# Filler matmuls on TensorE during the attention prologue, and a new order of the TensorE steps within a beat

A Trainium2 kernel in raw Bass, reviewed for correctness before it was run.

## The reference

~~~python
import numpy as np
import jax
import jax.numpy as jnp
def _softmax(x, axis=-1):
    return jax.nn.softmax(x, axis=axis)
def _gelu(x):
    return jax.nn.gelu(x, approximate=True)
def _silu(x):
    return jax.nn.silu(x)
def _sigmoid(x):
    return jax.nn.sigmoid(x)
def _layernorm(x, axis=-1, eps=1e-05):
    m = jnp.mean(x, axis=axis, keepdims=True)
    v = jnp.var(x, axis=axis, keepdims=True)
    return (x - m) / jnp.sqrt(v + eps)
def _scatter_add(tgt, idx, src, axis=0):
    return tgt.at[idx].add(src)
def _segment_sum(src, seg, n):
    return jax.ops.segment_sum(src, seg, n)
kernel_name = 'mk_cond_resid_d1_seqx_r8_c0465b'
def setup_inputs(seed: int=0):
    np.random.seed(seed)
    _w = jnp.asarray
    def _rec_inputs():
        import jax
        import jax.numpy as jnp
        _rk = jax.random.key(seed)
        x = 7.22e-05 + 1 * jax.random.normal(jax.random.fold_in(_rk, 1), (32, 128, 128), jnp.float32)
        _lenS = 128 - jax.random.randint(jax.random.fold_in(_rk, 7), (32,), 0, max(1, 128 // 4) + 1, jnp.int32)
        _lenS2 = 128 - jax.random.randint(jax.random.fold_in(_rk, 8), (32,), 0, max(1, 128 // 4) + 1, jnp.int32)
        cond_256 = 0.000887014 + 1.03683 * jax.random.normal(jax.random.fold_in(_rk, 11), (32, 32), jnp.float32)
        return (x, cond_256)
    x, cond_256 = _rec_inputs()
    def _L0_cond_setup():
        import jax, jax.numpy as jnp
        import numpy as np
        D_MODEL = 128
        D_T = 32
        N_HEADS = 16
        HIDDEN = 4 * D_MODEL
        EPS = 1e-06
        def _tc_rmsnorm(x, t, gw, gb, bw, bb):
            g = (t @ gw.T + gb)[:, None, :]
            b = (t @ bw.T + bb)[:, None, :]
            inv_rms = jax.lax.rsqrt(jnp.mean(x * x, axis=-1, keepdims=True) + EPS)
            return g * x * inv_rms + b
        def _attention(x, Wq, Wk, Wv, Wo):
            B, L, D = x.shape
            H = N_HEADS
            dh = D // H
            scale = np.sqrt(dh).astype(np.float32)
            q = (x @ Wq.T).reshape(B, L, H, dh)
            k = (x @ Wk.T).reshape(B, L, H, dh)
            v = (x @ Wv.T).reshape(B, L, H, dh)
            attn = jnp.einsum('blhd,bmhd->bhlm', q, k) / scale
            p = jax.nn.softmax(attn, axis=-1)
            o = jnp.einsum('bhlm,bmhd->blhd', p, v).reshape(B, L, D)
            return o @ Wo.T
        def _swiglu(x, gate_w, hid_w, out_w):
            return jax.nn.silu(x @ gate_w.T) * (x @ hid_w.T) @ out_w.T
        key = jax.random.key(seed)
        ks = jax.random.split(key, 20)
        B, L = (8, 128)
        s_d = 1.0 / np.sqrt(D_MODEL)
        s_t = 1.0 / np.sqrt(D_T)
        s_h = 1.0 / np.sqrt(HIDDEN)
        return {'x': jax.random.normal(ks[0], (B, L, D_MODEL), jnp.float32), 't': jax.random.normal(ks[1], (B, D_T), jnp.float32), 'Wq': jax.random.normal(ks[2], (D_MODEL, D_MODEL), jnp.float32) * s_d, 'Wk': jax.random.normal(ks[3], (D_MODEL, D_MODEL), jnp.float32) * s_d, 'Wv': jax.random.normal(ks[4], (D_MODEL, D_MODEL), jnp.float32) * s_d, 'Wo': jax.random.normal(ks[5], (D_MODEL, D_MODEL), jnp.float32) * s_d, 'g1w': jax.random.normal(ks[6], (D_MODEL, D_T), jnp.float32) * s_t, 'g1b': jnp.ones((D_MODEL,), jnp.float32), 'b1w': jax.random.normal(ks[7], (D_MODEL, D_T), jnp.float32) * s_t, 'b1b': jnp.zeros((D_MODEL,), jnp.float32), 'g2w': jax.random.normal(ks[8], (D_MODEL, D_T), jnp.float32) * s_t, 'g2b': jnp.ones((D_MODEL,), jnp.float32), 'b2w': jax.random.normal(ks[9], (D_MODEL, D_T), jnp.float32) * s_t, 'b2b': jnp.zeros((D_MODEL,), jnp.float32), 'gate_w': jax.random.normal(ks[10], (HIDDEN, D_MODEL), jnp.float32) * s_d, 'hid_w': jax.random.normal(ks[11], (HIDDEN, D_MODEL), jnp.float32) * s_d, 'out_w': jax.random.normal(ks[12], (D_MODEL, HIDDEN), jnp.float32) * s_h}
    _L0_cond_all = _L0_cond_setup()
    _L0_cond_in = {k: v for k, v in _L0_cond_all.items() if k in ('Wq', 'Wk', 'Wv', 'Wo', 'g1w', 'g1b', 'b1w', 'b1b', 'g2w', 'g2b', 'b2w', 'b2b', 'gate_w', 'hid_w', 'out_w')}
    del _L0_cond_all
    return {'x': x, 'cond_256': cond_256, 'L0_cond_Wq': _L0_cond_in['Wq'], 'L0_cond_Wk': _L0_cond_in['Wk'], 'L0_cond_Wv': _L0_cond_in['Wv'], 'L0_cond_Wo': _L0_cond_in['Wo'], 'L0_cond_g1w': _L0_cond_in['g1w'], 'L0_cond_g1b': _L0_cond_in['g1b'], 'L0_cond_b1w': _L0_cond_in['b1w'], 'L0_cond_b1b': _L0_cond_in['b1b'], 'L0_cond_g2w': _L0_cond_in['g2w'], 'L0_cond_g2b': _L0_cond_in['g2b'], 'L0_cond_b2w': _L0_cond_in['b2w'], 'L0_cond_b2b': _L0_cond_in['b2b'], 'L0_cond_gate_w': _L0_cond_in['gate_w'], 'L0_cond_hid_w': _L0_cond_in['hid_w'], 'L0_cond_out_w': _L0_cond_in['out_w']}
def reference(x, cond_256, L0_cond_Wq, L0_cond_Wk, L0_cond_Wv, L0_cond_Wo, L0_cond_g1w, L0_cond_g1b, L0_cond_b1w, L0_cond_b1b, L0_cond_g2w, L0_cond_g2b, L0_cond_b2w, L0_cond_b2b, L0_cond_gate_w, L0_cond_hid_w, L0_cond_out_w):
    import jax
    import jax.numpy as jnp
    def _L0_cond_ref(x, t, Wq, Wk, Wv, Wo, g1w, g1b, b1w, b1b, g2w, g2b, b2w, b2b, gate_w, hid_w, out_w):
        import jax, jax.numpy as jnp
        import numpy as np
        D_MODEL = 128
        D_T = 32
        N_HEADS = 16
        HIDDEN = 4 * D_MODEL
        EPS = 1e-06
        def _tc_rmsnorm(x, t, gw, gb, bw, bb):
            g = (t @ gw.T + gb)[:, None, :]
            b = (t @ bw.T + bb)[:, None, :]
            inv_rms = jax.lax.rsqrt(jnp.mean(x * x, axis=-1, keepdims=True) + EPS)
            return g * x * inv_rms + b
        def _attention(x, Wq, Wk, Wv, Wo):
            B, L, D = x.shape
            H = N_HEADS
            dh = D // H
            scale = np.sqrt(dh).astype(np.float32)
            q = (x @ Wq.T).reshape(B, L, H, dh)
            k = (x @ Wk.T).reshape(B, L, H, dh)
            v = (x @ Wv.T).reshape(B, L, H, dh)
            attn = jnp.einsum('blhd,bmhd->bhlm', q, k) / scale
            p = jax.nn.softmax(attn, axis=-1)
            o = jnp.einsum('bhlm,bmhd->blhd', p, v).reshape(B, L, D)
            return o @ Wo.T
        def _swiglu(x, gate_w, hid_w, out_w):
            return jax.nn.silu(x @ gate_w.T) * (x @ hid_w.T) @ out_w.T
        x = x + _attention(_tc_rmsnorm(x, t, g1w, g1b, b1w, b1b), Wq, Wk, Wv, Wo)
        return x + _swiglu(_tc_rmsnorm(x, t, g2w, g2b, b2w, b2b), gate_w, hid_w, out_w)
    x = x + _L0_cond_ref(x, cond_256, L0_cond_Wq, L0_cond_Wk, L0_cond_Wv, L0_cond_Wo, L0_cond_g1w, L0_cond_g1b, L0_cond_b1w, L0_cond_b1b, L0_cond_g2w, L0_cond_g2b, L0_cond_b2w, L0_cond_b2b, L0_cond_gate_w, L0_cond_hid_w, L0_cond_out_w)
    return x
_drawn_inputs = setup_inputs
def setup_inputs(seed=0):
    import zlib
    import numpy as np
    out = dict(_drawn_inputs(seed))
    spreads = {'L0_cond_g1b': (1.0, 0.2),
     'L0_cond_b1b': (0.0, 0.1),
     'L0_cond_g2b': (1.0, 0.2),
     'L0_cond_b2b': (0.0, 0.1)}
    factors = {}
    for name, (base, spread) in spreads.items():
        noise = np.random.default_rng([zlib.crc32(name.encode()), seed]).standard_normal(out[name].shape)
        drawn = base * np.exp(spread * noise) if base else spread * noise
        out[name] = jnp.asarray(drawn.astype(out[name].dtype))
    for name, factor in factors.items():
        out[name] = (out[name] * factor).astype(out[name].dtype)
    return out
~~~

## The kernel before

This version passed the check below.

Parts that the change does not touch are left out, as marked.

~~~python
from contextlib import ExitStack
import concourse.bass as bass
from concourse import mybir
ALU = mybir.AluOpType
ACT = mybir.ActivationFunctionType
AX = mybir.AxisListType
F32 = mybir.dt.float32
F32R = mybir.dt.float32r
BF16 = mybir.dt.bfloat16
EPS = 1e-6
def bass_cond_transformer_block(
    nc: bass.Bass,
    x: bass.AP,
    cond: bass.AP,
    mod_w: bass.AP,
    mod_b: bass.AP,
    attn_w: bass.AP,
    ffn_in_w: bass.AP,
    ffn_out_w: bass.AP,
    out: bass.AP,
):
    L, B, D = x.shape
    DT = cond.shape[0]
    H = 16
    DH = D // H
    HC = ffn_out_w.shape[1]
    NB = 4
    G = B // NB
    W = NB * L
    HALVES = 2
    HH = H // HALVES
    HQ = 4
    BEATS = 2 * NB
    BW = HALVES * HQ * L
    WIN = 2
    PB = NB // WIN
    PW = PB * L
    PIECES = WIN * HC
    VW = 32
    VROW = HH * VW + DH
    DEN = HALVES * DH
    PARTS = 3
    Q_PART = [0, 0, 0, 1, 1, 2]
    K_PART = [0, 1, 2, 0, 1, 0]
    NBUF = 3
    PBUF = 3
    HALF_ROWS = 64
    RAW_ROWS = 62
    SHIFT = RAW_ROWS
    STK = 16 * 2 * len(Q_PART)
    SCALE = float(DH) ** -0.5
    assert D == 128 and L == 128 and W == 512 and B % (2 * NB) == 0 and H * DH == D and HC == 4
    MEAN, XT1, HI1 = -28, -27, -20
    VALUE, KEY, QUERY = -11, -19, -18
    STACK = -17
    RAW, MAXT = -11, -3
    PV = 1
    OT, TR2, NORM, TRO, WO, X1, INV2, XT2, HI2, RESID = 2, 2, 2, 3, 3, 4, 5, 6, 7, 6
    FFN, OUT, FINAL = 10, 15, 17
    LAST = BEATS * (G - 1) + FINAL + HC
    SPREAD = BEATS * (G - 1) + MAXT + 1 - FFN
    ctx = ExitStack()
    with ctx:
        def sb(name, shape, dt=F32):
            return ctx.enter_context(nc.sbuf_tensor(name, shape, dt))
        def bank(name, width=512):
            return ctx.enter_context(nc.psum_tensor(name, [128, width], F32))
        def sem(name):
            return ctx.enter_context(nc.semaphore(name))
# ... lines 70 to 74 left out
        ffn_out_s = sb("ffn_out_s", [128, HC, D])
        qk_hi = sb("qk_hi", [D, 2, D], F32R)
        qk_lo = sb("qk_lo", [D, 2, D], F32R)
        ffn_hi = sb("ffn_hi", [D, 2, HC * 128], F32R)
        ffn_lo = sb("ffn_lo", [D, 2, HC * 128], F32R)
# ... lines 80 to 120 left out
        raw = bank("raw", BW)
        pv = bank("pv")
        tok = bank("tok")
        ffn = bank("ffn")
# ... lines 125 to 197 left out
                                     parts[:, g % 2, part, :]).then_inc(s_stack[buf(g)], 16)
            def shift_row(g, i, ready):
                sp.wait_ge(ready, g + 1)
                sp.dma_start(qs[buf(g)][SHIFT + i::HALF_ROWS, :, :].rearrange("p h w -> p (h w)"),
                             shift[:, i, :]).then_inc(s_shiftrow[buf(g)], 16)
            def store(g, w):
                sp.wait_ge(s_fin, WIN * g + w + 1)
                sp.dma_start(out.rearrange("l b d -> l (b d)")[:, window_cols(g, w)],
                             x_s[:, window_cols(g, w)]).then_inc(s_out, 16)
            def stack(g):
                if g >= NBUF:
                    sp.wait_ge(s_score, BEATS * (g - NBUF + 1))
                else:
                    sp.wait_ge(s_zeroq[g], 1)
                    sp.wait_ge(s_zerok[g], 1)
                    sp.wait_ge(s_ones, 1)
                    for i in range(2):
                        sp.dma_start(ks[g][SHIFT + i::HALF_ROWS, :, :].rearrange("p h w -> p (h w)"),
                                     ones[:]).then_inc(s_onerows[g], 16)
                stack_rows(g, ks, kp, K_PART, 0, s_khi)
                stack_rows(g, qs, qp, Q_PART, 0, s_qhi)
                stack_rows(g, ks, kp, K_PART, 1, s_kmid)
                stack_rows(g, ks, kp, K_PART, 2, s_klo)
                if g > 0:
                    stack_rows(g, qs, qp, Q_PART, 1, s_qmid)
                stack_rows(g, qs, qp, Q_PART, 2, s_qlo)
            x_cols = x.rearrange("l b d -> l (b d)")
            sp.dma_start(x_s[:, 0:W], x_cols[:, 0:W]).then_inc(s_x[0], 16)
            sp.dma_start(mod_b_s[:], mod_b).then_inc(s_modb, 16)
            sp.dma_start(attn_w_s[:], attn_w).then_inc(s_attnw, 16)
            sp.dma_start(x_s[:, W:2 * W], x_cols[:, W:2 * W]).then_inc(s_x[1], 16)
            sp.dma_start(ffn_in_s[:], ffn_in_w).then_inc(s_ffnin, 16)
            sp.dma_start(ffn_out_s[:], ffn_out_w).then_inc(s_ffnout, 16)
            sp.dma_start(x_s[:, 2 * W:], x_cols[:, 2 * W:]).then_inc(s_xrest, 16)
            stack(0)
            stack(1)
            shift_row(0, 0, s_shi)
            shift_row(0, 1, s_slo)
            for T in range(LAST + 1):
                for g, w in due(T, FINAL, WIN, HC):
                    store(g, w)
                for g, _ in due(T, MAXT, since=1):
                    shift_row(g, 0, s_shi)
                    shift_row(g, 1, s_slo)
                for g, _ in due(T, STACK, since=2, floor=QUERY + 2 * BEATS + 5):
                    stack(g)
            sp.wait_ge(s_out, 16 * WIN * G)
        @block.tensor
        def _(pe):
            def split_product(dst, w_hi, w_lo, v_hi, v_lo):
                pe.matmul(dst, w_hi, v_hi, start=True, stop=False)
                pe.matmul(dst, w_hi, v_lo, start=False, stop=False)
                return pe.matmul(dst, w_lo, v_hi, start=False, stop=True)
            def a_transpose(g, b, T=None):
                pe.wait_ge(s_xs1, g + 1)
                if T is not None:
                    if scores_in(T) is not None:
                        pe.wait_ge(s_exp, T + 1)
                elif early(g, b):
                    pe.wait_ge(s_xn1, NB * g + b)
                elif NB * g + b > 1:
                    pe.wait_ge(s_xn1, NB * g + b - 1)
                pe.transpose(xt1_dst(g, b), xs1[:, g % 2, b, :], ident[:]).then_inc(s_xt1, 1)
            def a_values(g):
                pe.wait_ge(s_xn1, NB * (g + 1))
                if g == 0:
                    pe.wait_ge(s_attnw, 16)
                    pe.wait_ge(s_krest, 1)
                else:
                    pe.wait_ge(s_qrest, max(g + 1, 3))
                if g > 3:
                    pe.wait_ge(s_fin, WIN * (g - 3))
                for b in range(NB):
                    mm = pe.matmul(proj[:, b * L:(b + 1) * L], xn1[:, g % 3, b, :], attn_w_s[:, 2, :],
                                   start=True, stop=True)
                mm.then_inc(s_v, 1)
            def a_key(g):
                pe.wait_ge(s_lo1, 2 * (g + 1))
                if g == 0:
                    pe.wait_ge(s_wlo, 1)
                elif g == 1:
                    pe.wait_ge(s_qrest, 1)
                else:
                    pe.wait_ge(s_qrest, g)
                    pe.wait_ge(s_va, g if g > 2 else 1)
                split_product(key_dst(g)[:], qk_hi[:, 1, :], qk_lo[:, 1, :], xn1_hi[:], xn1_lo[:]).then_inc(s_k, 1)
            def a_query(g):
                if g == 1:
                    pe.wait_ge(s_va, 1)
                elif g > 1:
                    pe.wait_ge(s_krest, g + 1)
                split_product(query_dst(g)[:], qk_hi[:, 0, :], qk_lo[:, 0, :], xn1_hi[:], xn1_lo[:]).then_inc(s_q, 1)
            def b_raw(g, t):
                if t == 0:
                    pe.wait_ge(s_stack[buf(g)], stacked(g))
                if g == 0:
                    if t == 1:
                        pe.wait_ge(s_xn1, 2 * NB)
                    if t >= 2:
                        pe.wait_ge(s_max, t - 1)
                else:
                    pe.wait_ge(s_max, BEATS * g + t)
                for j in range(HQ):
                    for e in range(HALVES):
                        h8 = HQ * (t % 2) + j
                        mm = pe.matmul(raw_dst(g, t)[:, pair_cols(e, j)],
                                       qs[buf(g)][tile_rows(e, RAW_ROWS), h8, batch_cols(t)],
                                       ks[buf(g)][tile_rows(e, RAW_ROWS), h8, batch_cols(t)], start=True, stop=True)
                mm.then_inc(s_raw, 1)
            def b_maxT(g):
                pe.wait_ge(s_max, BEATS * (g + 1))
                if g == 0:
                    pe.wait_ge(s_nmax0, 2)
                pe.transpose(pv[:, 3 * L:4 * L], nmax[g % 2][:], ident[:]).then_inc(s_maxT, 1)
            def c_score(g, t):
                if t == 0:
                    pe.wait_ge(s_shiftrow[buf(g)], shifted(g))
                    if g < NBUF:
                        pe.wait_ge(s_onerows[g], 32)
                if t % 2 == 0:
                    pe.wait_ge(s_xn1, min(NB * (g + 3) + 2 + t // 2, NB * G))
                if BEATS * g + t > 0:
                    pe.wait_ge(s_exp, BEATS * g + t)
                for j in range(HQ):
                    for e in range(HALVES):
                        h8 = HQ * (t % 2) + j
                        mm = pe.matmul(score[:, pair_cols(e, j)],
                                       ks[buf(g)][tile_rows(e, HALF_ROWS), h8, batch_cols(t)],
                                       qs[buf(g)][tile_rows(e, HALF_ROWS), h8, batch_cols(t)], start=True, stop=True)
                mm.then_inc(s_score, 1)
            def c_pv(g, t, T):
                if t == 0:
                    pe.wait_ge(s_va, g + 1)
                pe.wait_ge(s_exp, BEATS * g + t + 1)
                for f, i in due(T - 1, XT2, NB, 2):
                    pe.wait_ge(s_xn2, NB * f + i + 1)
                for f, _ in due(T - 1, MAXT):
                    pe.wait_ge(s_slo, f + 1)
                for e in range(HALVES):
                    for j in range(HQ):
                        at = e * HH * VW + (HQ * (t % 2) + j) * VW
                        mm = pe.matmul(pv[VW * j:VW * j + VW, (t % 2) * L:(t % 2 + 1) * L],
                                       va[buf(g)][:, t // 2, at:at + VW], p_s[:, (BEATS * g + t) % PBUF, pair_cols(e, j)],
                                       start=(e == 0), stop=(e == HALVES - 1))
                mm.then_inc(s_pv, 1)
            def c_tr2(g, i):
                pe.wait_ge(s_ot, NB * g + i + 1)
                if NB * g + i > 0:
                    pe.wait_ge(s_x1, NB * g + i)
                for r in range(2):
                    mm = pe.transpose(tok[:, r * L:(r + 1) * L], ot_s[:, i % 2, r * L:(r + 1) * L], ident[:])
                mm.then_inc(s_tr2, 1)
            def c_tro(g, i):
                pe.wait_ge(s_o, NB * g + i + 1)
                pe.transpose(tok[:, 2 * L:3 * L], o_s[:], ident[:]).then_inc(s_oTp, 1)
            def c_wo(g, i):
                pe.wait_ge(s_oT, NB * g + i + 1)
                pe.matmul(tok[:, 3 * L:4 * L], oT_s[:], attn_w_s[:, 3, :], start=True, stop=True).then_inc(s_wo, 1)
            def d_xt2(g, i, T):
                pe.wait_ge(s_xs2, NB * g + i + 1)
                if g == G - 1 and i > 0:
                    pe.wait_ge(s_xn2, NB * g + i)
                for f, n in due(T, OT, NB, 2):
                    pe.wait_ge(s_ot, NB * f + n + 1)
                pe.transpose(pv[:, 2 * L:3 * L], xs2[:, i, :], ident[:]).then_inc(s_xt2, 1)
            def d_gate_up(g, p):
                w, ch = divmod(p, HC)
                if g == 0 and p == 0:
                    pe.wait_ge(s_wlo, 2)
                if ch == 0:
                    pe.wait_ge(s_lo2, NB * g + PB * (w + 1))
                n = PIECES * g + p
                if 0 < n < SPREAD:
                    pe.wait_ge(s_h, n)
                elif SPREAD <= n < SPREAD + 2:
                    pe.wait_ge(s_max, BEATS * G)
                elif n >= SPREAD + 2:
                    pe.wait_ge(s_h, n - 2)
                cs = slice(ch * 128, ch * 128 + 128)
                hi, lo = (x[:, PB * w:PB * (w + 1), :].rearrange("d b l -> d (b l)") for x in (xn2_hi, xn2_lo))
                split_product(ffn_dst(n)[:, 0:PW], ffn_hi[:, 0, cs], ffn_lo[:, 0, cs], hi, lo)
                split_product(ffn_dst(n)[:, PW:2 * PW], ffn_hi[:, 1, cs], ffn_lo[:, 1, cs], hi, lo).then_inc(s_up, 1)
            def d_out(g, w, half):
                if g == 0 and w == 0 and half == 0:
                    pe.wait_ge(s_ffnout, 16)
                if half == 0:
                    if w == 0:
                        pe.wait_ge(s_qrest, min(g + 5, G))
                        pe.wait_ge(s_va, min(g + 4, G))
                        if g > 0:
                            pe.wait_ge(s_fin, WIN * g)
                    else:
                        pe.wait_ge(s_fin, WIN * g + 1)
                pe.wait_ge(s_h, PIECES * g + HC * w + 2 * half + 2)
                for ch in (2 * half, 2 * half + 1):
                    for b in range(PB):
                        mm = pe.matmul(proj[:, b * D:(b + 1) * D], hT[:, HC * w + ch, b * L:(b + 1) * L],
                                       ffn_out_s[:, ch, :], start=(ch == 0 and b == 0), stop=(ch == HC - 1),
                                       skip_group_check=True)
                mm.then_inc(s_y, 1)
            pe.wait_ge(s_modw, 32)
            for i in range(4):
                mm = pe.matmul(tok[:, i * B:(i + 1) * B], mod_w_s[:, i, :], cond_s[:], start=True, stop=True)
            mm.then_inc(s_modp, 1)
            pe.wait_ge(s_mod, 4)
            pe.wait_ge(s_ident, 1)
            for b in range(NB):
                a_transpose(0, b)
            a_key(0)
            a_query(0)
            for b in range(NB):
                a_transpose(1, b)
            a_values(0)
            a_key(1)
            a_query(1)
            for t in range(BEATS):
                b_raw(0, t)
                if t >= HQ:
                    a_transpose(2, t - HQ)
            b_maxT(0)
            for t in range(3):
                b_raw(1, t)
                if t < 2:
                    a_transpose(3, t)
            for T in range(LAST + 1):
                for g, t in due(T, 0, BEATS):
                    c_score(g, t)
                for g, t in due(T, RAW, BEATS, since=1):
                    if BEATS * g + RAW + t >= 0:
                        b_raw(g, t)
                for g, t in due(T, PV, BEATS):
                    c_pv(g, t, T)
                for g, p in due(T, FFN, PIECES):
                    d_gate_up(g, p)
                for g, i in due(T, TRO, NB, 2):
                    c_tro(g, i)
                for g, _ in due(T, VALUE, since=1, floor=QUERY + 2 * BEATS + 5):
                    a_values(g)
                for g, _ in due(T, MAXT, since=1):
                    b_maxT(g)
                for g, b in due(T, XT1, NB, 2, since=3):
                    if not early(g, b):
                        a_transpose(g, b, T)
                for w in range(WIN):
                    for g, half in due(T, OUT + HC * w, 2):
                        d_out(g, w, half)
                for g, i in due(T, WO, NB, 2):
                    c_wo(g, i)
                for g, _ in due(T, KEY, since=2, floor=KEY + 2 * BEATS + 4):
                    a_key(g)
                for g, _ in due(T, QUERY, since=2, floor=QUERY + 2 * BEATS + 4):
                    a_query(g)
                for g, i in due(T, XT2, NB, 2):
                    d_xt2(g, i, T)
                for g, i in due(T, TR2, NB, 2):
                    c_tr2(g, i)
        @block.scalar
        def _(act):
            def a_mean(g):
                act.wait_ge(s_xrest, 16)
                act.wait_ge(s_inv1, g)
                for b in range(NB):
                    act.activation(sqx[:, b, :], x_s[:, bass.ds(g * W + b * D, D)], ACT.Square, scale=float(D) ** -0.5,
                                   accum_out=sq1[:, b:b + 1]).then_inc(s_sq1, 1)
            def a_norm(g, b):
                act.wait_ge(s_xt1, NB * g + b + 1)
                if b == 0 and g >= 3:
                    act.wait_ge(s_v, g - 2)
                    act.wait_ge(s_lo1, 2 * (g - 2))
                act.activation(xn1[:, g % 3, b, :], xt1_dst(g, b), ACT.Identity,
                               scale=mod[:, 0, bass.ds(g * NB + b, 1)],
                               bias=mod[:, 1, bass.ds(g * NB + b, 1)]).then_inc(s_xn1, 1)
            def a_values(g):
                act.wait_ge(s_v, g + 1)
                if g < NBUF:
                    act.wait_ge(s_va0[g], 3)
                else:
                    act.wait_ge(s_pv, BEATS * (g - NBUF + 1))
                heads = va[buf(g)][:].rearrange("l b (e q) -> l (b e) q", e=HALVES)[:, :, 0:HH * VW]
                act.activation(heads.rearrange("l n (h v) -> l n h v", v=VW)[:, :, :, 0:DH],
                               proj[:].rearrange("l (n h d) -> l n h d", h=HH, d=DH), ACT.Copy).then_inc(s_va, 1)
            def a_high(g, ready, src, dst, done):
                act.wait_ge(ready, g + 1)
                if g > 1:
                    act.wait_ge(s_stack[buf(g - 2)], stacked(g - 2))
                act.activation(dst[:, g % 2, 0, :], src[:], ACT.Copy).then_inc(done, 1)
            def a_middle(g, ready, rest, dst, done):
                act.wait_ge(ready, g + 1)
                act.activation(dst[:, g % 2, 1, :], rest[:], ACT.Copy).then_inc(done, 1)
            def c_exp(g, t):
                n = BEATS * g + t
                act.wait_ge(s_score, n + 1)
                if n >= PBUF:
                    act.wait_ge(s_pv, n - PBUF + 1)
                act.activation(p_s[:, n % PBUF, :], score[:], ACT.Exp, scale=SCALE).then_inc(s_exp, 1)
            def c_ot(g, i):
                act.wait_ge(s_pv, BEATS * g + 2 * i + 2)
                if NB * g + i >= 2:
                    act.wait_ge(s_tr2, NB * g + i - 1)
                act.activation(ot_s[:, i % 2, :], pv[:, 0:2 * L], ACT.Copy).then_inc(s_ot, 1)
            def c_oT(g, i):
                act.wait_ge(s_oTp, NB * g + i + 1)
                if NB * g + i > 0:
                    act.wait_ge(s_wo, NB * g + i)
                act.activation(oT_s[:], tok[:, 2 * L:3 * L], ACT.Copy).then_inc(s_oT, 1)
            def d_norm(g, i):
                act.wait_ge(s_xt2, NB * g + i + 1)
                if g > 0:
                    act.wait_ge(s_lo2, NB * (g - 1) + i + 1)
                act.activation(xn2[:, i, :], pv[:, 2 * L:3 * L], ACT.Identity,
                               scale=mod[:, 2, bass.ds(g * NB + i, 1)],
                               bias=mod[:, 3, bass.ds(g * NB + i, 1)]).then_inc(s_xn2, 1)
            def d_tanh(g, p):
                n = PIECES * g + p
                if n == 0:
                    act.wait_ge(s_table, 1)
                act.wait_ge(s_up, n + 1)
                if n >= 2:
                    act.wait_ge(s_gated, n - 1)
                act.activation(th[:, p % 2, :], ffn_dst(n)[:, 0:PW], ACT.Tanh, scale=0.5).then_inc(s_tanh, 1)
            def zero_fill(dst, done):
                act.activation(dst, zero[:].to_broadcast([128, dst.shape[1]]), ACT.Copy).then_inc(done, 1)
            def stack_middle_queries():
                act.wait_ge(s_qmid, 1)
                act.wait_ge(s_zeroq[0], 1)
                for r in range(len(Q_PART)):
                    if Q_PART[r] == 1:
                        act.dma_start(qs[0][r::DH, :, :].rearrange("p h w -> p (h w)"),
                                      qp[:, 0, 1, :]).then_inc(s_stack[0], 16)
            act.dma_start(mod_w_s[:], mod_w).then_inc(s_modw, 16)
            act.dma_start(cond_s[:], cond).then_inc(s_modw, 16)
            act.wait_ge(s_mhalf, 1)
            act.activation(th[:, 0, 0:NB], mhalf[:], ACT.Exp).then_inc(s_table, 1)
            act.wait_ge(s_modp, 1)
            act.wait_ge(s_modb, 16)
            for i in range(4):
                act.activation(mod[:, i, :], tok[:, i * B:(i + 1) * B], ACT.Identity,
                               bias=mod_b_s[:, i:i + 1]).then_inc(s_mod, 1)
            act.wait_ge(s_mod, 4)
            for b in range(NB):
                a_norm(0, b)
            a_high(0, s_k, key_dst(0), kp, s_khi)
            a_high(0, s_q, query_dst(0), qp, s_qhi)
            a_middle(0, s_krest, k_rest, kp, s_kmid)
            a_middle(0, s_qrest, q_rest, qp, s_qmid)
            stack_middle_queries()
            for b in range(NB):
                a_norm(1, b)
            a_values(0)
            a_high(1, s_k, key_dst(1), kp, s_khi)
            a_high(1, s_q, query_dst(1), qp, s_qhi)
            a_middle(1, s_krest, k_rest, kp, s_kmid)
            a_middle(1, s_qrest, q_rest, qp, s_qmid)
            a_mean(2)
            act.wait_ge(s_zero, 1)
            zero_fill(qs[2][:].rearrange("d h w -> d (h w)").bitcast(F32), s_zeroq[2])
            zero_fill(ks[2][:].rearrange("d h w -> d (h w)").bitcast(F32), s_zerok[2])
            for b in range(NB):
                a_norm(2, b)
            a_mean(3)
            zero_fill(va[1][:].rearrange("l b v -> l (b v)"), s_va0[1])
            zero_fill(va[2][:].rearrange("l b v -> l (b v)"), s_va0[2])
            for b in range(2):
                a_norm(3, b)
            for T in range(LAST + 1):
                for g, t in due(T, 0, BEATS):
                    c_exp(g, t)
                for g, i in due(T, OT, NB, 2):
                    c_ot(g, i)
                for g, _ in due(T, MEAN, since=4):
                    a_mean(g)
                for g, p in due(T, FFN, PIECES):
                    d_tanh(g, p)
                for g, i in due(T, TRO, NB, 2):
                    c_oT(g, i)
                for g, i in due(T, XT2, NB, 2):
                    d_norm(g, i)
                for g, _ in due(T, VALUE, since=1, floor=QUERY + 2 * BEATS + 5):
                    a_values(g)
                for g, b in due(T, XT1, NB, 2, since=3):
                    if not early(g, b):
                        a_norm(g, b)
                for g, _ in due(T, QUERY, since=2, floor=QUERY + 2 * BEATS + 4):
                    a_high(g, s_q, query_dst(g), qp, s_qhi)
                for g, _ in due(T, KEY + 1, since=2, floor=KEY + 2 * BEATS + 5):
                    a_middle(g, s_krest, k_rest, kp, s_kmid)
                for g, _ in due(T, QUERY + 1, since=2, floor=QUERY + 2 * BEATS + 5):
                    a_middle(g, s_qrest, q_rest, qp, s_qmid)
                for g, _ in due(T, KEY, since=2, floor=KEY + 2 * BEATS + 4):
                    a_high(g, s_k, key_dst(g), kp, s_khi)
        @block.vector
        def _(dve):
            def a_mean(g):
                dve.wait_ge(s_x[g], 16)
                dve.wait_ge(s_inv1, g)
                for b in range(NB):
                    xb = x_s[:, bass.ds(g * W + b * D, D)]
                    dve.scalar_tensor_tensor(out=sqx[:, b, :], in0=xb, scalar=1.0 / D, in1=xb,
                                             op0=ALU.mult, op1=ALU.mult, accum_out=sq1[:, b:b + 1]).then_inc(s_sq1, 1)
            def a_hi(g, n):
                dve.wait_ge(s_xn1, NB * g + 2 * n + 2)
                if n == 0 and g > 0:
                    dve.wait_ge(s_q, g)
                    dve.wait_ge(s_lo1, 2 * g)
                dve.tensor_copy(xn1_hi[:, 2 * n * L:2 * (n + 1) * L],
                                xn1[:, g % 3, 2 * n:2 * n + 2, :].rearrange("d b l -> d (b l)")).then_inc(s_hi1, 1)
            def a_rest(g, src, parts, rest, high, lowest, done):
                dve.wait_ge(high, g + 1)
                if g > 0:
                    dve.wait_ge(lowest, g)
                dve.tensor_tensor(rest[:], src[:], parts[:, g % 2, 0, :], ALU.subtract).then_inc(done, 1)
            def lowest_queries():
                dve.wait_ge(s_qmid, 1)
                dve.tensor_tensor(qp[:, 0, 2, :], q_rest[:], qp[:, 0, 1, :], ALU.subtract).then_inc(s_qlo, 1)
            def b_max(g, t):
                dve.wait_ge(s_raw, BEATS * g + t + 1)
                if t == 0:
                    if g == 0:
                        dve.wait_ge(s_nmax0, 2)
                    if g >= 2:
                        dve.wait_ge(s_maxT, g - 1)
                heads = nmax[g % 2][:, 0:H * NB].rearrange("l (e q j b) -> l e q j b", e=HALVES, q=2, j=HQ)
                dve.tensor_reduce(heads[:, :, t % 2, :, t // 2],
                                  raw_dst(g, t)[:].rearrange("l (e j m) -> l e j m", e=HALVES, j=HQ),
                                  AX.X, ALU.max, negate=True).then_inc(s_max, 1)
            def b_shift(g):
                dve.wait_ge(s_maxT, g + 1)
                if g > 0:
                    dve.wait_ge(s_shiftrow[buf(g - 1)], shifted(g - 1))
                dve.tensor_copy(shift[:, 0, :], pv[0:H * NB, 3 * L:4 * L]).then_inc(s_shi, 1)
                dve.wait_ge(s_shi, g + 1)
                dve.tensor_tensor(shift[:, 1, :], pv[0:H * NB, 3 * L:4 * L], shift[:, 0, :],
                                  ALU.subtract).then_inc(s_slo, 1)
            def c_norm(g, i):
# ... lines 632 to 685 left out
            dve.wait_ge(s_attnw, 16)
            dve.tensor_copy(qk_hi[:], attn_w_s[:, 0:2, :]).then_inc(s_whi, 1)
            a_mean(1)
            dve.memset(va[0][:], 0.0).then_inc(s_va0[0], 1)
# ... lines 690 to 733 left out
        def _(pool):
# ... lines 735 to 804 left out
            pool.wait_ge(s_whi, 1)
            pool.tensor_tensor(qk_lo[:], attn_w_s[:, 0:2, :], qk_hi[:].bitcast(F32), ALU.subtract).then_inc(s_wlo, 1)
            a_lo(0, 0)
            a_lo(0, 1)
# ... lines 809 to 846 left out
def kernel(x, cond_256, L0_cond_Wq, L0_cond_Wk, L0_cond_Wv, L0_cond_Wo, L0_cond_g1w, L0_cond_g1b, L0_cond_b1w,
# ... lines 848 to 871 left out
    aps = [nc.dram_tensor(n, a.shape, mybir.dt.from_np(a.dtype), kind="ExternalInput").ap() for n, a in arrays.items()]
    batch, length, _ = x.shape
    out = nc.dram_tensor("out_y", (length, batch, dim), F32, kind="ExternalOutput").ap()
# ... lines 875 to 878 left out
~~~

## The change

The change aims to stop TensorE from idling while the first raw-score beats wait on VectorE's max reductions. `keep_busy(n)` issues dummy matmuls on the resident `qk_hi` and `qk_lo` weights into the `pv` columns that the first two P·V beats later overwrite, so that the array's clock stays at full rate into the main loop. In the main loop, `c_pv` moves ahead of `b_raw`, because its `s_exp` wait has already been met by `c_score` in the same beat, so P·V need not queue behind a wait on `s_max`.

~~~diff
--- before.py
+++ after.py
@@ -394,8 +394,12 @@
                         mm = pe.matmul(proj[:, b * D:(b + 1) * D], hT[:, HC * w + ch, b * L:(b + 1) * L],
                                        ffn_out_s[:, ch, :], start=(ch == 0 and b == 0), stop=(ch == HC - 1),
                                        skip_group_check=True)
                 mm.then_inc(s_y, 1)
+            def keep_busy(n):
+                for _ in range(n):
+                    pe.matmul(pv[:, 0:2 * L], qk_hi[:, 0, :], qk_lo[:].rearrange("d p n -> d (p n)"),
+                              start=True, stop=True)
             pe.wait_ge(s_modw, 32)
             for i in range(4):
                 mm = pe.matmul(tok[:, i * B:(i + 1) * B], mod_w_s[:, i, :], cond_s[:], start=True, stop=True)
             mm.then_inc(s_modp, 1)
@@ -411,23 +415,25 @@
             a_key(1)
             a_query(1)
             for t in range(BEATS):
                 b_raw(0, t)
+                keep_busy(2)
                 if t >= HQ:
                     a_transpose(2, t - HQ)
             b_maxT(0)
             for t in range(3):
                 b_raw(1, t)
+                keep_busy(2)
                 if t < 2:
                     a_transpose(3, t)
             for T in range(LAST + 1):
                 for g, t in due(T, 0, BEATS):
                     c_score(g, t)
+                for g, t in due(T, PV, BEATS):
+                    c_pv(g, t, T)
                 for g, t in due(T, RAW, BEATS, since=1):
                     if BEATS * g + RAW + t >= 0:
                         b_raw(g, t)
-                for g, t in due(T, PV, BEATS):
-                    c_pv(g, t, T)
                 for g, p in due(T, FFN, PIECES):
                     d_gate_up(g, p)
                 for g, i in due(T, TRO, NB, 2):
                     c_tro(g, i)
~~~

## The check

The check is the build for the chip, then a run in the instruction-level simulator with its race detector on. The run must end, and the outputs must be finite and agree with the reference within bounds. The ways it can end:

A. it passes
B. a data race: two accesses to the same memory (SBUF, PSUM or DRAM) that nothing orders, a PSUM bank conflict among them
C. a semaphore race: a wait that different increments can meet, or an increment or clear that is not ordered with a wait and can change what the wait sees
D. deadlock or hang: instructions wait on each other for ever, whether the build finds the cycle, the simulator stops, or the run times out
E. NaN or inf turns up in an output or on the way
F. wrong values: finite, but they differ from the reference by more than the check allows
G. a read of memory that was never written or still holds another tile's data, or an access out of bounds
H. the build refuses the kernel: no space, an operand or instruction that the hardware rules do not allow, or a check of the builder such as low-precision accumulation
I. the chip stops the program with an error

## The review, before the run

**`keep_busy` operands: safe.** `qk_hi` and `qk_lo` are constants after the prologue. `a_key(0)` waits `s_wlo >= 1` earlier on the same engine, and Pool's subtract waits `s_whi`. Both operands are F32R, as in `split_product`. Stationary is 128×128 and moving is 128×256. The output is 256 fp32 columns, half a bank. Each matmul is its own closed group.

**`keep_busy` results: harmless as values.** Nothing reads `pv[:, 0:2 * L]` before `c_pv(0, 0)` and `c_pv(0, 1)` rewrite it with `start=(e == 0)`. Those writes are on the same engine, in order.

**The `pv` bank against its other users: least trust.** `pv` is one bank of 512 fp32 columns. `b_maxT(0)` transposes into `pv[:, 3 * L:4 * L]` and increments `s_maxT`. VectorE's `b_shift(0)` then reads `pv[0:H * NB, 3 * L:4 * L]` twice, on partitions 0–63, with increments of `s_shi` and `s_slo`. The filler writes columns 0–255 on all 128 partitions. The columns are disjoint, but the bank and quadrants 0 and 1 are shared. The Trainium skill's PSUM page treats TensorE writing and VectorE reading one bank and quadrant at once as a collision, even at disjoint columns.

The old code guards this hazard: `c_pv` has `for f, _ in due(T - 1, MAXT): pe.wait_ge(s_slo, f + 1)`, although its columns are also disjoint from the maxima. `c_pv(0, 0)` gets the same order through `c_score(0, 0)`, which waits for `s_shiftrow`, loaded after `s_shi` and `s_slo`.

The second prologue loop has no such guard. After `b_maxT(0)`, TensorE runs `b_raw(1, 0)`, then two filler matmuls.
- `b_raw(1, 0)` waits `s_max >= 8`, which `b_maxT(0)` already required.
- It also waits for `s_stack[buf(1)]`. SP issues `stack(1)` before `shift_row(0, 0, s_shi)`, so that wait does not imply the shift has been read.
- ACT's `a_middle(1, s_qrest, ...)` precedes `a_norm(2, 0)`, which `a_transpose(2, 1)` needs before `b_maxT(0)`. Group 1's residuals on VectorE are therefore also earlier than the shift.

No visible wait places the t = 0 filler after `b_shift(0)`. The distance is small too: eight raw matmuls on one side, and two dependent VectorE PSUM reads with a semaphore between them on the other. At t = 1 the wait is `s_max >= 9`, which helps only if VectorE runs `b_shift(0)` before `b_max(1, 0)`.

**First prologue loop.** Here the filler runs before `b_maxT(0)`. It is safe if no early `key_dst`, `query_dst` or `xt1_dst` lies in `pv`. Those helpers are left out. The early transposes probably avoid `pv`, because `b_maxT(0)` has no wait for their last ACT read. `key_dst(1)` is not excluded.

**Moving `c_pv` before `b_raw`.** `c_score` at T waits `s_exp >= T`, and `c_pv` at T handles beat T-1 with the same threshold, so no new wait arises there. `c_ot`'s read is ordered by `c_tr2`'s `s_ot` wait in the previous trip. The `s_xn2` and `s_slo` waits travel with `c_pv`.

Deadlock needs `b_shift(g)` to stand behind `b_max(g + 1, 1)` on VectorE. At T = 8g-2 the latter now needs a `b_raw` that follows the `s_slo` wait. The VectorE loop is hidden, but a shift at trip MAXT stands before it. Even if it hung, that would come at T = 6, after the prologue.

**Counts.** The filler increments nothing, so every threshold is unchanged.

**Numerics.** No live value changes. The weight products are finite.

**Remedy.** Wait `s_slo >= 1` before the filler in the second loop, or aim it at a bank with no reader.

Chances: A 0.12, B 0.79, C 0.01, D 0.04, E 0.01, F 0.01, G 0.01, H 0.01, I 0.00.

Forecast: B

## The result

The version failed with a data race.

~~~text
PsumBankConflict: PSUM bank conflict (core 0): DVE READ(pv) and the earlier PE WRITE(pv) both use PSUM bank 4, partitions 0-31, and nothing orders them: the earlier instruction is PE instruction #123 and engine DVE is only synchronized with PE instructions through #113. Two engines may not access one 2048-byte PSUM bank within the same 32-partition quadrant at the same time, reads included and whether or not their bytes overlap (here partitions 0-127 on PE and 0-63 on DVE): the bank is one single-ported RAM per partition and the hardware does not arbitrate. On trn2 the NEFF runs to completion and NRT reports TRAINIUM_NC_ERROR_TYPE_PSUM_COLLISION (NRT_EXEC_COMPLETED_WITH_ERR, code 1004), a colliding read can return corrupted data and a colliding Activation or DVE write is mostly dropped; measured for every pairing of a PE write, an Activation read or write and a DVE read or write in one block, clean across quadrants and across banks. Order the two with a semaphore wait, or put them on different banks. (neuron-cc's scheduler fences such pairs, in a pass concourse does not run; Tile serializes the accesses to each PSUM bank.)
Prior Instruction I-454 :  PE Matmult out=[dt.float32@pv_set:[[512, 128], [1, 256]]] in=[dt.float32r@qk_lo_set:[[256, 128], [1, 256]], dt.float32r@qk_hi_set:[[256, 128], [1, 128]]] start_tensor_calc=True stop_tensor_calc=True tile_size=(128, 128) tile_position=(0, 0) 
Current Instruction I-4339 : DVE TensorCopy wait:S[s_maxT]>=1 out=[dt.bfloat16@shift_set:[[256, 64], [1, 128]]] in=[dt.float32@pv_set+384:[[512, 64], [1, 128]]]  update:S[s_shi]++1
~~~

## The repair

A later version passed the same check. Against the failing version:

~~~diff
--- before.py
+++ after.py
@@ -391,38 +391,39 @@
                 pe.wait_ge(s_h, PIECES * g + HC * w + 2 * half + 2)
                 for ch in (2 * half, 2 * half + 1):
                     for b in range(PB):
                         mm = pe.matmul(proj[:, b * D:(b + 1) * D], hT[:, HC * w + ch, b * L:(b + 1) * L],
                                        ffn_out_s[:, ch, :], start=(ch == 0 and b == 0), stop=(ch == HC - 1),
                                        skip_group_check=True)
                 mm.then_inc(s_y, 1)
             def keep_busy(n):
                 for _ in range(n):
-                    pe.matmul(pv[:, 0:2 * L], qk_hi[:, 0, :], qk_lo[:].rearrange("d p n -> d (p n)"),
+                    pe.matmul(ffn[:, 0:2 * L], qk_hi[:, 0, :], qk_lo[:].rearrange("d p n -> d (p n)"),
                               start=True, stop=True)
             pe.wait_ge(s_modw, 32)
             for i in range(4):
                 mm = pe.matmul(tok[:, i * B:(i + 1) * B], mod_w_s[:, i, :], cond_s[:], start=True, stop=True)
             mm.then_inc(s_modp, 1)
             pe.wait_ge(s_mod, 4)
             pe.wait_ge(s_ident, 1)
             for b in range(NB):
                 a_transpose(0, b)
             a_key(0)
             a_query(0)
             for b in range(NB):
                 a_transpose(1, b)
             a_values(0)
             a_key(1)
             a_query(1)
             for t in range(BEATS):
                 b_raw(0, t)
-                keep_busy(2)
+                if t >= 2:
+                    keep_busy(2)
                 if t >= HQ:
                     a_transpose(2, t - HQ)
             b_maxT(0)
             for t in range(3):
                 b_raw(1, t)
                 keep_busy(2)
                 if t < 2:
                     a_transpose(3, t)
             for T in range(LAST + 1):
~~~

## Which parts matter

Each of these was run through the same check:

- only the part of the repair at lines 400 to 400 (from `pe.matmul(pv[:, 0:2 * L], qk_hi[:, 0, :], qk_lo[:].rearrange("d p n ->`) of the failing version: failed with a data race ("PsumBankConflict: PSUM bank conflict (core 0): Activation READ(ffn) and the earlier PE WRITE(ffn) both use PSUM bank 6, partitions 0-31, and nothing orders them: the earlier instruction is PE instruction #38 and engine Activation is only synchronized with PE instructions through #25. Two engines may not access one 2048-byte PSUM bank within the same 32-partition quadrant at the same time, reads included and whether or not their bytes overlap (here partitions 0-127 on PE and 0-127 on Activation): the bank is one single-ported RAM per partition and the har")
- only the part of the repair at lines 419 to 419 (from `keep_busy(2)`) of the failing version: failed with a data race, as before

## Why

**The fault.** `keep_busy` writes `pv[:, 0:2 * L]`, and in the second prologue loop it does so straight after `b_maxT(0)`. That transpose left the maxima in `pv[:, 3 * L:4 * L]` for VectorE. `b_shift(0)` reads them with `dve.tensor_copy(shift[:, 0, :], pv[0:H * NB, 3 * L:4 * L])`. Columns 0–255 and 384–511 are disjoint, but `pv` is one bank of 512 fp32 columns, and both accesses cover partitions 0–31.

**Counting to the message.** The PE instructions in code order are:
- 4 modulation matmuls and 4 transposes: 8
- `a_key(0)` and `a_query(0)`, three each: 14
- 4 transposes: 18
- `a_values(0)`: 22
- `a_key(1)`: 25
- `a_query(1)`: 28
- first loop, 8 trips of 8 raw and 2 filler matmuls, plus 4 transposes: 112
- `b_maxT(0)`: 113

Then `b_raw(1, 0)` is #114–#121 and the two fillers are #122 and #123. So #123 is the second filler at t = 0 of the second loop. VectorE "is only synchronized with PE instructions through #113" because the copy's only wait on PE is `s_maxT >= 1`, which that transpose raises.

In the other direction, TensorE waits for no `s_shi` or `s_slo` there. `b_raw(1, 0)` waits for `s_max >= 8`, already required by `b_maxT(0)`, and for `s_stack[buf(1)]`. SP issues `stack(1)` before `shift_row(0, 0, s_shi)`. The base version was ordered: in the printed code, its first writes to `pv` by name after the maxima come in `c_pv`, behind `c_score(0, 0)` and its wait on `s_shiftrow`.

**The repair.** Line 400 moves the filler's output to `ffn`, so no filler shares the maxima's bank. That removes this conflict, and it is a cure, because the accesses are now in different banks.

Line 400 alone fails differently: Activation reads `ffn` beside PE #38, synchronized only through #25. By the same count, #38 is the second filler after `b_raw(0, 0)` and #25 ends `a_key(1)`. The reader is therefore most likely `a_high(1, s_k, key_dst(1), kp, s_khi)`, with `key_dst(1)` in `ffn`.

The guard `if t >= 2:` drops the fillers of t = 0 and 1. `b_raw(0, 1)` waits for `s_xn1 >= 8`, which ACT reaches before that `a_high`. From t = 2, `b_raw` waits for `s_max >= 1`. VectorE presumably raises that after `a_rest` for group 1's key, which waits for `s_khi`. This orders the filler if VectorE's prologue, left out above, has that order.

The guard alone also fails, because the second loop still writes `pv`. Both lines are needed.

**Unrelated.** Moving `c_pv` ahead of `b_raw` stays in the passing version.

**Not settled.** The body of `key_dst` and VectorE's prologue order are not shown. Nor is it shown whether other filler trips in `pv` would have been reported after this one. Keeping `pv` and waiting for `s_slo >= 1` before the second loop's fillers is not run.

## On a chip

Yes, if the filler and the copy overlap in time: the Trainium skill's PSUM page says that a TensorE write and a VectorE read of one bank and quadrant raise a collision error even at disjoint columns, and that the colliding read mostly returns wrong data. The execute would end with status 1004, and `shift` could hold corrupted maxima. The order in the code leaves the overlap open, but no run on a chip is shown.

## The review in hindsight

The review named the cause, the place and the letter. The deciding step was "No visible wait places the t = 0 filler after `b_shift(0)`". It got there by listing each wait of `b_raw(1, 0)` and checking whether it implied that the shift had been read. Comparing with the `s_slo` guard already in `c_pv` showed that the hazard was known to the design.

One step was loose. It says that `a_transpose(2, 1)` needs `a_norm(2, 0)`. That holds only on the `early(g, b)` branch, whose definition is left out. On the other branch the wait is `s_xn1 >= 8`, and `a_transpose(2, 2)` is the first to need it. Both precede `b_maxT(0)`, so the conclusion stands.

The remedy "aim it at a bank with no reader" was sound as worded. The run of line 400 alone shows that the absence of readers has to be checked trip by trip: `ffn` had one at the first trip of the first loop.

## What to carry to other kernels

When a change adds a dummy or warm-up matmul, treat its output as a real write to the whole PSUM bank and quadrants it touches, even if nobody reads the values. List every access by another engine, read or write, to that bank at any column, and find the wait that orders each with the dummy matmul: a wait on TensorE for an access that comes before it, a wait on the other engine for one that comes after. Moving the output to another bank starts the same check again, since that bank may still hold an operand awaiting its reader.
